# Cross-attention, self-attention and a mixture-of-experts layer with token routing

A Trainium2 kernel in raw Bass, and a series of changes to it. Each change is traced through the code, then its result is given.

The kernel runs three phases over 64 batches: cross-attention, self-attention, whose output projection works on 128-row tiles of two batches, and an expert layer over rows sorted by their routed expert. In the second phase each compute engine walks the same software pipeline of eight-way unrolled slots, in which slot s works on batch s and on earlier batches at fixed lags. The tensor engine writes scores, transposes and products into PSUM banks, the vector engine takes maxima and normalises, the scalar engine does exponentials and copies, and the pool engine does layer-norm arithmetic. Each queue runs its own program. Counting semaphores such as `f_o_psum`, `f_on`, `f_onT_psum` and `f_oT_done` order the engines and guard the reuse of double buffers and of shared banks.

## The inputs

The reference program's inputs, by name, type and shape:

~~~text
x: float32 [64, 64, 128]
ctx_1024: float32 [64, 64, 128]
L0_xattn_gamma_x: float32 [128]
L0_xattn_beta_x: float32 [128]
L0_xattn_gamma_l: float32 [128]
L0_xattn_beta_l: float32 [128]
L0_xattn_Wq: float32 [128, 512]
L0_xattn_Wkv: float32 [128, 1024]
L0_xattn_Wo: float32 [512, 128]
L0_ffn_ln1_g: float32 [128]
L0_ffn_ln1_b: float32 [128]
L0_ffn_ln2_g: float32 [128]
L0_ffn_ln2_b: float32 [128]
L0_ffn_wq: float32 [128, 128]
L0_ffn_bq: float32 [128]
L0_ffn_wk: float32 [128, 128]
L0_ffn_bk: float32 [128]
L0_ffn_wv: float32 [128, 128]
L0_ffn_bv: float32 [128]
L0_ffn_wo: float32 [128, 128]
L0_ffn_bo: float32 [128]
L0_ffn_gate_w: float32 [128, 8]
L0_ffn_gate_b: float32 [8]
L0_ffn_w1: float32 [8, 128, 512]
L0_ffn_b1: float32 [8, 512]
L0_ffn_w2: float32 [8, 512, 128]
L0_ffn_b2: float32 [8, 128]
~~~

## The kernel

This version passes the check below. Parts that the changes do not touch are left out, as marked.

~~~python
from contextlib import ExitStack
import numpy as np
import concourse.bass as bass
from concourse import mybir
F32 = mybir.dt.float32
I32 = mybir.dt.int32
U32 = mybir.dt.uint32
ALU = mybir.AluOpType
ACT = mybir.ActivationFunctionType
AX = mybir.AxisListType
P = 128
B, S, D = 64, 64, 128
XH, XD = 8, 64
PAIRS = XH // 2
FH, FD = 16, 8
QUADS = 4
E, F = 8, 512
FC = F // P
EPS = 1e-5
TILES = B // 2
GB = 4
GROUPS = B // GB
UN = 8
ITER = B // UN
N = B * S
BLOCKS = N // P + E - 1
ROW = 2 * D + 1
NOWHERE = float(1 << 20)
VW = 34
C_ID, C_COS, C_SIN, C_TRI, C_HH = 0, 128, 192, 256, 384
C_E8, C_BLK, C_TOK, C_LNM, C_LNA = 388, 396, 396 + BLOCKS, 397 + BLOCKS, 398 + BLOCKS
C_W = 399 + BLOCKS
R_GX, R_BX, R_GL, R_BL, R_BO, R_G2, R_B2, R_GATE, R_MB2 = 0, 1, 2, 3, 4, 5, 6, 7, 8
R_N = 8 + E
K_G1, K_B1, K_BQ, K_BK, K_BV0, K_BV1, K_G2, K_B2, K_MB1 = range(9)
K_N = K_MB1 + E * FC
# ... lines 37 to 54 left out
def build(nc, kv_rows, x_tiles, consts, rows, cols, proj_w, xo_w, ffn_w, moe_w1, moe_w2, out):
    with ExitStack() as ctx:
        def sb(name, shape, dt=F32):
            return ctx.enter_context(nc.sbuf_tensor(name, shape, dt))
        def psum(name):
            return ctx.enter_context(nc.psum_tensor(name, [P, 512], F32))
        def sem(name):
            return ctx.enter_context(nc.semaphore(name))
# ... lines 63 to 93 left out
        pr = [sb(f"pr{i}", [P, 512]) for i in range(2)]
        prT = [sb(f"prT{i}", [P, 512]) for i in range(2)]
        nmax = [sb(f"nmax{i}", [P, 8]) for i in range(2)]
        esum = [sb(f"esum{i}", [P, 8]) for i in range(2)]
# ... lines 98 to 102 left out
        kT = [sb(f"kT{i}", [P, GB * S]) for i in range(2)]
        vb = [sb(f"vb{i}", [P, GB * QUADS * VW]) for i in range(2)]
        df = kvn
        on = [sb(f"on{i}", [P, S]) for i in range(2)]
# ... lines 107 to 114 left out
        def over(t, a, b):
            return t[:, a:b]
# ... lines 117 to 131 left out
        NR = 6
# ... lines 133 to 139 left out
        sorted_rows = nc.dram_tensor("sorted_rows", [BLOCKS * P, ROW], F32).ap()
# ... lines 141 to 182 left out
        def valid(n, count):
            return not isinstance(n, int) or 0 <= n < count
        def wait(eng, s, value):
            if not isinstance(value, int) or value > 0:
                eng.wait_ge(s, value)
        def apart(eng):
            eng.nop(nofuse=True)
        def pipeline(eng, slot, first=1):
            for i in range(-1, first):
                for j in range(UN):
                    slot(i, j)
            with eng.Fori(first, ITER - 1) as i:
                for j in range(UN):
                    slot(i, j)
            for i in range(ITER - 1, ITER + 1):
                for j in range(UN):
                    slot(i, j)
        def group(t, b, w=D):
            return t[:, b * w:(b + 1) * w]
# ... lines 202 to 221 left out
        f_pT_done = sem("f_pT_done")
        f_o_psum = sem("f_o_psum")
        f_rec = sem("f_rec")
        f_on = sem("f_on")
        f_onT_psum = sem("f_onT_psum")
        f_oT_done = sem("f_oT_done")
        f_wo_psum = sem("f_wo_psum")
        xf_done = sem("xf_done")
        b_own = sem("b_own")
# ... lines 231 to 263 left out
        bS, bPT, bU, bO, bQ, bK, bX = bk[0:2], bk[2], bk[3], bk[4], bk[5], bk[6], bk[7]
        def t_of(i, j, lag):
            return (UN // 2) * i + (j - lag) // 2
        def payx(t, n):
            v = pay[:, bass.ds(t * ROW, n * ROW)]
            return v.rearrange("p (n w) -> p n w", w=ROW)[:, :, D:2 * D]
        def payh(t):
            return pay[:, bass.ds(t * ROW, D)]
        def expert(eng, n):
            return eng.value_load(eid[0:1, bass.ds(n, 1)], min_val=0, max_val=E - 1)
        def blocks_pipeline(eng, slot):
            for n in range(-2, 4):
                slot(n, n % 2)
            with eng.Fori(2, (BLOCKS - 1) // 2) as i:
                slot(2 * i, 0)
                slot(2 * i + 1, 1)
            for n in range(2 * ((BLOCKS - 1) // 2), BLOCKS + 4):
                slot(n, n % 2)
        block = ctx.enter_context(nc.Block())
        @block.sync
        def _(sp):
            sp.dma_start(cst[:], consts).then_inc(consts_in, 16)
            def load_kv(g, par):
                wait(sp, z_ready, g - 1)
                sp.dma_start(kvraw[par][:], kv_rows[:, bass.ts(g, GB * D)]).then_inc(kv_in[par], 16)
# ... lines 289 to 303 left out
            for n in range(BLOCKS):
                sp.dma_start(sorted_rows[n * P:(n + 1) * P, :], fillb[:]).then_inc(filled, 16)
            with sp.Fori(3, GROUPS // 2) as i:
                for par in range(2):
                    load_kv(2 * i + par, par)
            sp.wait_ge(sorted_out, 16 * TILES)
            def load_rows(n, r):
                wait(sp, m_y, n - NR + 1)
                wait(sp, m_ids, n - NR + 1)
                sp.dma_start(hr[r][:], sorted_rows[bass.ts(n, P), :]).then_inc(hr_in[r], 16)
# ... lines 314 to 321 left out
        def _(pool):
            pool.memset(negh[:], -0.5).then_inc(ones_set, 1)
            pool.memset(ones128[:], 1.0).then_inc(ones128_set, 1)
            for i in range(2):
                for p in range(PAIRS):
                    pool.memset(qbd[i][p][:], 0.0)
                pool.memset(vb[i][:], 0.0).then_inc(zeros_set, 1)
            n_set = 2
            for i in range(2):
                v = vb[i].rearrange("p (n w) -> p n w", w=VW)
                for h in range(2):
                    pool.wait_ge(zeros_set, n_set)
# ... lines 334 to 356 left out
            def ln_affine(g, par):
                pool.wait_ge(z_ready, g + 1)
                z = kvn[par].rearrange("p (b d) -> p b d", b=GB)
                pool.tensor_tensor(z, z, lng.rearrange("p (b d) -> p b d", b=1).to_broadcast([P, GB, D]),
                                   ALU.mult).then_inc(zg_own, 1)
                pool.wait_ge(zg_own, g + 1)
                pool.tensor_tensor(z, z, lnb.rearrange("p (b d) -> p b d", b=1).to_broadcast([P, GB, D]),
                                   ALU.add).then_inc(kvn_ready, 1)
            def rope_add(n, g, par, p):
                pool.wait_ge(rope_mul, n + 1)
                if p == 0:
                    wait(pool, s_psum, GB * (g - 1))
                dst = kk[par][p].rearrange("p (b k) -> p b k", b=GB)[:, :, 0:S]
                pool.tensor_tensor(dst, rc[p % 2].rearrange("p (b k) -> p b k", b=GB),
                                   rs[p % 2].rearrange("p (b k) -> p b k", b=GB), ALU.add).then_inc(rope_done, 1)
            def normalise(s, q):
                pool.wait_ge(recip_done, s + 1)
                pv = pr[q].rearrange("p (a k) -> p a k", a=PAIRS)
                pool.tensor_tensor(pv, pv, rsum[q][:, 0:PAIRS].rearrange("p (a k) -> p a k", k=1)
                                   .to_broadcast([P, PAIRS, P]), ALU.mult).then_inc(p_norm, 1)
            def slot(i, j):
                s, g, jj = UN * i + j, 2 * i + j // GB, j % GB
                if jj == 0 and valid(g + 2, GROUPS):
                    ln_scale(g + 2, j // GB)
                if valid(s, B):
                    normalise(s, j % 2)
                if valid(g + 1, GROUPS):
                    rope_add(GB * (g + 1) + jj, g + 1, (j // GB + 1) % 2, jj)
                if jj == 2 and valid(g + 2, GROUPS):
                    ln_affine(g + 2, j // GB)
            pipeline(pool, slot)
# ... lines 388 to 397 left out
            def a_bias(g):
                pool.wait_ge(a_h, 2 * g + 2)
                hv = payx(2 * g, 2)
                pool.tensor_tensor(hv, hv, rowb[:, R_BO * D:(R_BO + 1) * D].rearrange("p (b d) -> p b d", b=1)
                                   .to_broadcast([P, 2, D]), ALU.add).then_inc(a_res, 1)
            def b_scale(t, par):
                pool.wait_ge(b_mv, t + 1)
                wait(pool, b_z, t - 1)
                apart(pool)
                pool.tensor_scalar(vet[:], mvt[par][:, 1:2], 1.0, EPS, ALU.mult, ALU.add).then_inc(b_ve, 1)
                pool.wait_ge(b_ve, t + 1)
                pool.tensor_tensor(sct[par][:], vet[:], negh[:, 0:1], ALU.pow).then_inc(b_sc, 1)
# ... lines 410 to 419 left out
            def slot2(i, j):
                s, g, jj, par = UN * i + j, 2 * i + j // GB, j % GB, j // GB
                if jj == 0 and valid(g + 2, GROUPS):
                    a_scale(g + 2, par)
                if jj == 2 and valid(g + 2, GROUPS):
                    a_bias(g + 2)
                if j % 2 == 1 and valid(t_of(i, j, 5), TILES):
                    b_scale(t_of(i, j, 5), ((j - 5) // 2) % 2)
                if j % 2 == 1 and valid(t_of(i, j, 7), TILES):
                    b_affine(t_of(i, j, 7), ((j - 7) // 2) % 2)
            pool.wait_ge(x1_done, TILES)
            pipeline(pool, slot2, first=2)
            pool.wait_ge(b_sc, TILES)
            tokf = pay.rearrange("p (t w) -> p t w", w=ROW)[:, :, 2 * D]
            pool.iota(tokf, pattern=[[P, TILES]], base=0, channel_multiplier=1,
                      allow_small_or_imprecise_dtypes=True).then_inc(tok_set, 1)
            pool.wait_ge(tok_set, 1)
            pool.wait_ge(filled, 16 * BLOCKS)
# ... lines 438 to 454 left out
        def _(act):
# ... lines 456 to 461 left out
            def exps(s, q):
                act.wait_ge(max_done, s + 1)
                wait(act, pT_psum, s - 1)
                wait(act, recip_done, s - 1)
                for p in range(PAIRS):
                    last = act.activation(pr[q][:, p * P:(p + 1) * P], bS[q][:, p * P:(p + 1) * P], ACT.Exp,
                                          bias=nmax[q][:, p:p + 1], accum_out=esum[q][:, p:p + 1])
                last.then_inc(exp_done, 1)
# ... lines 470 to 481 left out
            def u_copy(s, i, j):
                act.wait_ge(u_psum, s + 1)
                t = s // 2 if isinstance(s, int) else (UN // 2) * i + (j - 1) // 2
                if j % 2 == 1:
                    wait(act, o_psum, t - 1)
                q = ((j - 1) // 2) % 2
                dst = uT[q].rearrange("p (h b q) -> p h b q", h=XH, b=2)[:, :, (j - 1) % 2, :]
                act.activation(dst, bU[:].rearrange("p (h q) -> p h q", h=XH), ACT.Copy).then_inc(u_done, 1)
            def kvT_copy(g, par):
                act.wait_ge(kvT_psum, g + 1)
                wait(act, qkl_psum, GB * (g - 1))
                wait(act, kxr_psum, GB * (g - 1))
                act.activation(kvT[par][:], bX[:], ACT.Copy).then_inc(kvT_ready, 1)
            def slot(i, j):
                s, g, jj = UN * i + j, 2 * i + j // GB, j % GB
                if valid(s, B):
                    exps(s, j % 2)
                if valid(g + 1, GROUPS):
                    queries(GB * (g + 1) + jj, g + 1, (j // GB + 1) % 2, jj)
                if valid(s - 1, B):
                    u_copy(s - 1, i, j)
                if jj == 3 and valid(g + 2, GROUPS):
                    kvT_copy(g + 2, j // GB)
            pipeline(act, slot)
            act.wait_ge(ffn_in, 32)
            def hnT_copy(g, par):
                act.wait_ge(hT_psum, g + 1)
                wait(act, v_psum, g - 1)
                act.activation(hnT[par], bk[4][:, 0:2 * P], ACT.Identity, scale=colv[:, K_G1:K_G1 + 1],
                               bias=colv[:, K_B1:K_B1 + 1]).then_inc(hnT_ready, 1)
            def v_copy(g, par):
                act.wait_ge(v_psum, g + 1)
                wait(act, f_o_psum, GB * (g - 1))
                src = bk[6][:, 0:2 * P].rearrange("p (c a w) -> p c a w", c=2, w=32)
                dst = vb[par].rearrange("p (c b a w) -> p c b a w", c=2, b=2, w=VW)
                for b in range(2):
                    for h in range(2):
                        last = act.activation(dst[64 * h:64 * h + 64, :, b, :, 16 * h:16 * h + 16],
                                              src[64 * b:64 * b + 64, :, :, 16 * h:16 * h + 16], ACT.Copy)
                last.then_inc(v_done, 1)
            def f_exps(s, q):
                act.wait_ge(f_sub, s + 1)
                wait(act, f_pT_psum, s - 1)
                act.activation(pr[q][:], df[q][:], ACT.Exp, scale=float(FD) ** -0.5).then_inc(f_exp, 1)
            def f_pT(s, q):
                act.wait_ge(f_pT_psum, s + 1)
                wait(act, f_o_psum, s - 1)
                act.activation(prT[q][:], bk[2][:], ACT.Copy).then_inc(f_pT_done, 1)
            def oT_copy(s, i, j):
                act.wait_ge(f_onT_psum, s + 1)
                jb = (j - 3) % 4
                if jb % 2 == 0:
                    wait(act, f_wo_psum, t_of(i, j, 3) - 1)
                for h in range(2):
                    last = act.activation(oT[jb // 2][64 * h:64 * h + 64, S * (jb % 2):S * (jb % 2) + S],
                                          bk[3][0:64, 256 + 64 * h:256 + 64 * h + 64], ACT.Identity,
                                          bias=colv[0:64, K_BV0 + h:K_BV0 + h + 1])
                last.then_inc(f_oT_done, 1)
            def gT_copy(t, q):
                act.wait_ge(gT_psum, t + 1)
                wait(act, lg_psum, t - 1)
                act.activation(gT[q][:], bk[7][:, 256:384], ACT.Identity, scale=colv[:, K_G2:K_G2 + 1],
                               bias=colv[:, K_B2:K_B2 + 1]).then_inc(gT_done, 1)
            def slot2(i, j):
                s, g, jj, par = UN * i + j, 2 * i + j // GB, j % GB, j // GB
                if valid(s - 2, B):
                    f_pT(s - 2, j % 2)
                if valid(s - 3, B):
                    oT_copy(s - 3, i, j)
                if valid(s, B):
                    f_exps(s, j % 2)
                if jj == 1 and valid(g + 1, GROUPS):
                    v_copy(g + 1, (par + 1) % 2)
                if jj == 3 and valid(g + 2, GROUPS):
                    hnT_copy(g + 2, par)
                if j % 2 == 1 and valid(t_of(i, j, 7), TILES):
                    gT_copy(t_of(i, j, 7), ((j - 7) // 2) % 2)
            pipeline(act, slot2, first=2)
            act.wait_ge(eid_ready, 1)
            def mid_copy(n, q):
                act.wait_ge(m_1_psum, n + 1)
                wait(act, m_T_psum, n - 1)
                act.activation(mid[q][:], bk[1 + q][:], ACT.Copy).then_inc(m_mid, 1)
            def relu_half(n, q):
                e = expert(act, n)
                act.wait_ge(m_T_psum, n + 1)
                wait(act, m_2_psum, n - 1)
                for c in (0, 1):
                    last = act.activation(mT[q][:, c * P:(c + 1) * P], bk[3][:, c * P:(c + 1) * P], ACT.Relu,
                                          bias=colv[:, bass.ds(e * FC + (K_MB1 + c), 1)])
                last.then_inc(m_T_act, 1)
            def slot3(n, q):
                if valid(n - 1, BLOCKS):
                    relu_half(n - 1, 1 - q)
                if valid(n, BLOCKS):
                    mid_copy(n, q)
            blocks_pipeline(act, slot3)
        @block.vector
        def _(dve):
            dve.wait_ge(consts_in, 16)
            def ln_stats(g, par):
                dve.wait_ge(kv_in[par], 16 * (half_up(g) + 1))
                wait(dve, mv_ready, g)
                for b in range(GB):
                    last = dve.bn_stats(st6[:, 6 * b:6 * b + 6], group(kvraw[par], b))
                last.then_inc(stats_own, 1)
                dve.wait_ge(stats_own, g + 1)
                wait(dve, sc_ready, g - 1)
                apart(dve)
                for b in range(GB):
                    last = dve.bn_aggr(mv[par][:, 2 * b:2 * b + 2], st6[:, 6 * b:6 * b + 6])
                last.then_inc(mv_ready, 1)
            def half_up(g):
                return g // 2 if isinstance(g, int) else g_half[0]
            g_half = [None]
            def ln_apply(g, par):
                dve.wait_ge(sc_ready, g + 1)
                wait(dve, kvT_psum, g - 1)
                wait(dve, kvu_ready, g - 1)
                for b in range(GB):
                    last = dve.tensor_scalar(group(kvn[par], b), group(kvraw[par], b), mv[par][:, 2 * b:2 * b + 1],
                                             sc[par][:, b:b + 1], ALU.subtract, ALU.mult)
                last.then_inc(z_ready, 1)
            def kvu_copy(g, par):
                dve.wait_ge(kvn_ready, g + 1)
                wait(dve, u_psum, GB * (g - 1))
                dve.tensor_copy(kvu[par][:], kvn[par][:]).then_inc(kvu_ready, 1)
            def row_max(s, q):
                dve.wait_ge(s_psum, s + 1)
                wait(dve, exp_done, s - 1)
                dve.tensor_reduce(nmax[q][:, 0:PAIRS], bS[q][:].rearrange("p (a k) -> p a k", a=PAIRS), AX.X,
                                  ALU.max, negate=True).then_inc(max_done, 1)
            def pT_copy(s, q):
                dve.wait_ge(pT_psum, s + 1)
                wait(dve, u_psum, s - 1)
                dve.tensor_copy(prT[q][:], bPT[:]).then_inc(pT_done, 1)
            def rope(n, p):
                dve.wait_ge(kxr_psum, n + 1)
# ... lines 620 to 626 left out
            def recip(s, q):
                dve.wait_ge(exp_done, s + 1)
                wait(dve, p_norm, s - 1)
                dve.reciprocal(rsum[q][:, 0:PAIRS], esum[q][:, 0:PAIRS]).then_inc(recip_done, 1)
            def residual(t):
                dve.wait_ge(o_psum, t + 1)
                if isinstance(t, int) and t == 0:
                    dve.wait_ge(x_in, 16)
                xt = x1[:, bass.ts(t, D)]
                dve.tensor_tensor(xt, bO[:, 0:D], xt, ALU.add).then_inc(x1_done, 1)
            def slot(i, j):
# ... lines 638 to 641 left out
                if valid(s - 1, B):
                    pT_copy(s - 1, (j - 1) % 2)
                if jj == 0 and valid(g, GROUPS):
                    kvu_copy(g, par)
                if jj == 0 and valid(g + 2, GROUPS):
                    ln_stats(g + 2, par)
                if jj == 1 and valid(g + 2, GROUPS):
                    ln_apply(g + 2, par)
                if valid(s, B):
                    recip(s, j % 2)
                if valid(g + 1, GROUPS):
                    rope(GB * (g + 1) + jj, jj)
                if j % 2 == 1 and valid(t_of(i, j, 3), TILES):
                    residual(t_of(i, j, 3))
            pipeline(dve, slot)
            dve.wait_ge(ffn_in, 32)
            dve.wait_ge(x1_done, TILES)
            dve.wait_ge(z_ready, GROUPS)
            def a_stats(g, par):
                wait(dve, a_mv, g)
# ... lines 662 to 681 left out
            def qk_copy(g, par):
                dve.wait_ge(qk_psum, g + 1)
                wait(dve, f_s_psum, GB * (g - 1))
                src = bk[5][:, 0:GB * S].rearrange("p (b q) -> p b q", b=GB)
                dst = qm[par].rearrange("p (b h q) -> p b h q", b=GB, h=4)
                for h in range(4):
                    dve.tensor_scalar(dst[:, :, h, :], src, colv[:, K_BQ:K_BQ + 1],
                                      cst[:, C_HH + h:C_HH + h + 1], ALU.add, ALU.mult)
                dve.tensor_scalar(kT[par][:], bk[5][:, GB * S:2 * GB * S], colv[:, K_BK:K_BK + 1], None,
                                  ALU.add).then_inc(qk_done, 1)
            def f_row_max(s, q):
                dve.wait_ge(f_s_psum, s + 1)
                sv = bS[q][:].rearrange("p (a k) -> p a k", a=8)
                wait(dve, f_sub, s - 1)
                dve.tensor_reduce(nmax[q][:], sv, AX.X, ALU.max, negate=True).then_inc(f_max, 1)
                dve.wait_ge(f_max, s + 1)
                wait(dve, f_exp, s - 1)
                dve.tensor_tensor(df[q].rearrange("p (a k) -> p a k", a=8), sv,
                                  nmax[q].rearrange("p (a k) -> p a k", k=1).to_broadcast([P, 8, S]),
                                  ALU.add).then_inc(f_sub, 1)
            def f_norm(s, q):
                dve.wait_ge(f_o_psum, s + 1)
                wait(dve, f_on, s - 1)
                ov = bk[3][:, 0:QUADS * VW].rearrange("p (a w) -> p a w", w=VW)
                rv = rsum[q].rearrange("p (a two) -> p a two", two=2)
                dve.reciprocal(rv, ov[:, :, 32:34]).then_inc(f_rec, 1)
                dve.wait_ge(f_rec, s + 1)
                wait(dve, f_onT_psum, s - 1)
                for h in range(2):
                    pp = slice(64 * h, 64 * h + 64)
                    last = dve.tensor_tensor(
                        on[q][pp, :].rearrange("p (a b d) -> p a b d", a=QUADS, b=2),
                        ov[pp, :, 0:32].rearrange("p a (b h d) -> p a b h d", b=2, h=2)[:, :, :, h, :],
                        rsum[q][pp, :].rearrange("p (a b d) -> p a b d", a=QUADS, d=1)
                        .to_broadcast([64, QUADS, 2, FD]), ALU.mult)
                last.then_inc(f_on, 1)
            def xf_add(t):
                dve.wait_ge(f_wo_psum, t + 1)
                if isinstance(t, int):
                    dve.wait_ge(a_res, t // 2 + 1)
                else:
                    dve.wait_ge(a_res, a_need[0])
                xv = payx(t, 1)[:, 0, :]
                dve.tensor_tensor(xv, bk[7][:, 0:D], xv, ALU.add).then_inc(xf_done, 1)
            a_need = [None]
            def b_stats(t, par):
                dve.wait_ge(xf_done, t + 1)
                wait(dve, b_mv, t)
                apart(dve)
                dve.bn_stats(st6t[:], payx(t, 1)[:, 0, :]).then_inc(b_own, 1)
                dve.wait_ge(b_own, t + 1)
                wait(dve, b_sc, t - 1)
                wait(dve, b_z, t - 1)
                apart(dve)
                dve.bn_aggr(mvt[par][:], st6t[:]).then_inc(b_mv, 1)
            def b_apply(t, par):
                dve.wait_ge(b_sc, t + 1)
                wait(dve, gT_psum, t - 1)
                wait(dve, b_g, t - 1)
                dve.tensor_scalar(hz[par][:], payx(t, 1)[:, 0, :], mvt[par][:, 0:1], sct[par][:, 0:1],
                                  ALU.subtract, ALU.mult).then_inc(b_z, 1)
            def lg_copy(t):
                dve.wait_ge(lg_psum, t + 1)
                dve.tensor_tensor(lg[:, bass.ts(t, E)], bk[7][:, 128:128 + E],
                                  rowb[:, R_GATE * D:R_GATE * D + E], ALU.add).then_inc(lg_done, 1)
            def slot2(i, j):
                s, g, jj, par = UN * i + j, 2 * i + j // GB, j % GB, j // GB
                if valid(s, B):
                    f_row_max(s, j % 2)
                if j % 2 == 0 and valid(t_of(i, j, 6), TILES):
                    b_apply(t_of(i, j, 6), ((j - 6) // 2) % 2)
                if j % 2 == 0 and valid(t_of(i, j, 8), TILES):
                    lg_copy(t_of(i, j, 8))
                if j % 2 == 1 and valid(t_of(i, j, 5), TILES):
                    t = t_of(i, j, 5)
                    a_need[0] = 2 * i + (j - 5) // 4 + 1
                    xf_add(t)
                if valid(s - 2, B):
                    f_norm(s - 2, j % 2)
                if jj == 0 and valid(g + 1, GROUPS):
                    qk_copy(g + 1, (par + 1) % 2)
                if j % 2 == 1 and valid(t_of(i, j, 5), TILES):
                    b_stats(t_of(i, j, 5), ((j - 5) // 2) % 2)
                if jj == 0 and valid(g + 2, GROUPS):
                    a_stats(g + 2, par)
                if jj == 2 and valid(g + 2, GROUPS):
                    a_apply(g + 2, par)
            pipeline(dve, slot2, first=2)
            steps = [0]
            def step(ins):
                steps[0] += 1
                ins.then_inc(route, 1)
                dve.wait_ge(route, steps[0])
            def te(t):
                return t.rearrange("p (t e) -> p t e", e=E)
            def over_e(t):
                return t.rearrange("p (t e) -> p t e", e=1).to_broadcast([P, TILES, E])
            def over_t(t):
                return t.rearrange("p (t e) -> p t e", t=1).to_broadcast([P, TILES, E])
            dve.wait_ge(lg_done, TILES)
            step(dve.tensor_reduce(rmx[:], te(lg[:]), AX.X, ALU.max))
            step(dve.tensor_tensor(te(ra), te(lg[:]), over_e(rmx[:]), ALU.is_ge))
            step(dve.tensor_tensor(te(rb), te(ra), over_t(cst[:, C_E8:C_E8 + E]), ALU.mult))
            step(dve.tensor_reduce(rmx[:], te(rb), AX.X, ALU.min))
            dve.tensor_tensor(te(oh[:]), over_t(cst[:, C_E8:C_E8 + E]), over_e(rmx[:]),
                              ALU.is_equal).then_inc(oh_ready, 1)
            dve.wait_ge(cnt_psum, 1)
            step(dve.tensor_copy(rcnt, bk[1][:, 0:TILES * E]))
            step(dve.tensor_copy(rpre, bk[0][:, 0:TILES * E]))
            src, dst, k = rcnt, ra, 1
            while k < TILES:
                dve.tensor_copy(dst[:, 0:k * E], src[:, 0:k * E])
                step(dve.tensor_tensor(dst[:, k * E:], src[:, k * E:], src[:, 0:(TILES - k) * E], ALU.add))
                src, dst, k = dst, (rb if dst is ra else ra), 2 * k
            total = src[:, (TILES - 1) * E:TILES * E]
            step(dve.tensor_scalar(sm8[0][:], total, float(P - 1), None, ALU.add))
# ... lines 798 to 801 left out
            while k < E:
                dve.tensor_copy(b[:, 0:k], a[:, 0:k])
                step(dve.tensor_tensor(b[:, k:E], a[:, k:E], a[:, 0:E - k], ALU.add))
                a, b, k = b, (sm8[3] if b is sm8[2] else sm8[2]), 2 * k
            step(dve.tensor_tensor(sm8[4][:], a[:], sm8[1][:], ALU.subtract))
            step(dve.tensor_scalar(sm8[5][:], sm8[4][:], float(P), None, ALU.mult))
# ... lines 808 to 821 left out
            def hT_copy(n, q):
                dve.wait_ge(m_hT_psum, n + 1)
                wait(dve, m_1_psum, n - 1)
                dve.tensor_copy(hT[q], bk[0][:, 0:P]).then_inc(m_hT, 1)
            def relu_half(n, q, e):
                dve.wait_ge(m_T_psum, n + 1)
                wait(dve, m_2_psum, n - 1)
                for c in (2, 3):
                    last = dve.tensor_scalar(mT[q][:, c * P:(c + 1) * P], bk[4][:, (c - 2) * P:(c - 1) * P],
                                             colv[:, bass.ds(e * FC + (K_MB1 + c), 1)], 0.0, ALU.add, ALU.max)
                last.then_inc(m_T_dve, 1)
            def result(n, q, r, e):
# ... lines 834 to 837 left out
                dve.wait_ge(m_yb, n + 1)
                sent = n // 2 if isinstance(n, int) else n_half[0]
                wait(dve, out_sent[q], 16 * sent)
                dve.tensor_copy(ids[q][:], hr[r][:, 2 * D:ROW]).then_inc(m_ids, 1)
                dve.tensor_tensor(ys[q], yb[q], hr[r][:, D:2 * D], ALU.add).then_inc(m_y, 1)
            n_half = [None]
            def slot3(n, k):
                e1 = expert(dve, n - 1) if valid(n - 1, BLOCKS) else None
                e2 = expert(dve, n - 2) if valid(n - 2, BLOCKS) else None
                if valid(n - 2, BLOCKS):
                    result(n - 2, k % 2, (k - 2) % NR, e2)
                if valid(n + 1, BLOCKS):
                    hT_copy(n + 1, (k + 1) % 2)
                if valid(n - 1, BLOCKS):
                    relu_half(n - 1, (k - 1) % 2, e1)
# ... lines 853 to 861 left out
        def _(pe):
# ... lines 863 to 868 left out
            for h in range(2):
                for p in range(PAIRS):
                    last = pe.matmul(bk[1 + h][:, p * D:(p + 1) * D], wvT[64 * h:64 * h + 64, p * P:(p + 1) * P],
                                     xo[64 * h:64 * h + 64, p * D:(p + 1) * D], start=True, stop=True)
                last.then_inc(wvo_ready, 1)
            pe.wait_ge(wvo_copied, 2)
            def kv_transposes(g, par):
                pe.wait_ge(kvn_ready, g + 1)
                wait(pe, kvT_ready, g)
                for b in range(GB):
                    last = pe.transpose(bX[:, b * P:(b + 1) * P], group(kvn[par], b), ident)
                last.then_inc(kvT_psum, 1)
            def project(n, g, par, p):
# ... lines 882 to 886 left out
                w = slice(p * P, (p + 1) * P)
                pe.matmul(bQ[:, 0:half], wq[:, w], kv[:, :, S:2 * S], start=True, stop=True)
                pe.matmul(bQ[:, half:2 * half], wk[:, w], kv[:, :, S:2 * S], start=True, stop=True).then_inc(qkl_psum, 1)
                wait(pe, rope_mul, n)
                pe.matmul(bK[:, 0:half], wk[:, w], kv[:, :, 0:S], start=True, stop=True)
                pe.matmul(bK[:, half:2 * half], wks[:, w], kv[:, :, 0:S], start=True, stop=True).then_inc(kxr_psum, 1)
            def scores(s, g, par, b, q):
                if b == 0:
                    pe.wait_ge(qkl_done, GB * (g + 1))
                    pe.wait_ge(rope_done, GB * (g + 1))
                wait(pe, exp_done, s - 1)
                for p in range(PAIRS):
                    last = pe.matmul(bS[q][:, p * P:(p + 1) * P], qbd[par][p][:, b * P:(b + 1) * P],
                                     kk[par][p][:, b * P:(b + 1) * P], start=True, stop=True)
                last.then_inc(s_psum, 1)
            def p_transposes(s, q):
                pe.wait_ge(p_norm, s + 1)
                wait(pe, pT_done, s)
                for p in range(PAIRS):
                    last = pe.transpose(bPT[:, p * P:(p + 1) * P], pr[q][:, p * P:(p + 1) * P], ident)
                last.then_inc(pT_psum, 1)
            def values(s, g, par, b, q):
                pe.wait_ge(pT_done, s + 1)
                pe.wait_ge(kvu_ready, g + 1)
                wait(pe, u_done, s)
                pe.matmul(bU[:], group(kvu[par], b), prT[q][:], start=True, stop=True).then_inc(u_psum, 1)
            def outputs(t, q):
                pe.wait_ge(u_done, 2 * t + 2)
                wait(pe, x1_done, t)
                for h in range(XH):
                    col = ((h % 2) * PAIRS + h // 2) * D
                    last = pe.matmul(bO[:, 0:D], uT[q][:, h * P:(h + 1) * P], wvo[:, col:col + D],
                                     start=(h == 0), stop=(h == XH - 1))
                last.then_inc(o_psum, 1)
            def slot(i, j):
# ... lines 922 to 924 left out
                if valid(s - 1, B):
                    p_transposes(s - 1, (j - 1) % 2)
                if valid(g + 1, GROUPS):
                    project(GB * (g + 1) + jj, g + 1, (par + 1) % 2, jj)
                if valid(s - 1, B):
                    gp = g if jj else g - 1
                    values(s - 1, gp, par if jj else (par + 1) % 2, (jj - 1) % GB, (j - 1) % 2)
                if j % 2 == 1 and valid(t_of(i, j, 3), TILES):
                    outputs(t_of(i, j, 3), ((j - 3) // 2) % 2)
                if jj == 3 and valid(g + 2, GROUPS):
                    kv_transposes(g + 2, par)
            pipeline(pe, slot)
# ... lines 937 to 940 left out
            def h_transposes(g, par):
                pe.wait_ge(a_z, 2 * g + 2)
                wait(pe, hnT_ready, g)
                for b in range(2):
                    last = pe.transpose(bk[4][:, b * P:(b + 1) * P], h2z[par][:, b * D:(b + 1) * D], ident)
                last.then_inc(hT_psum, 1)
            def qk(g, par):
                pe.wait_ge(hnT_ready, g + 1)
                wait(pe, qk_done, g)
                pe.matmul(bk[5][:, 0:GB * S], fwq, hnT[par], start=True, stop=True)
                pe.matmul(bk[5][:, GB * S:2 * GB * S], fwk, hnT[par], start=True, stop=True).then_inc(qk_psum, 1)
            def v(g, par):
                wait(pe, v_done, g)
                for b in range(2):
                    last = pe.matmul(bk[6][:, b * P:(b + 1) * P], hnT[par][:, b * P:(b + 1) * P], fwv,
                                     start=True, stop=True)
                last.then_inc(v_psum, 1)
            def f_scores_wait(s, g, b):
                if b == 0:
                    pe.wait_ge(qk_done, g + 1)
                wait(pe, f_sub, s - 1)
            def f_scores_quad(s, par, b, q, a):
                if a:
                    pe.wait_ge(f_quad, (QUADS - 1) * s + a)
                pp = slice(32 * a, 32 * a + 32)
                for k in range(2):
                    last = pe.matmul(bS[q][:, (2 * a + k) * S:(2 * a + k + 1) * S],
                                     qm[par][pp, (2 * b + k) * P:(2 * b + k + 1) * P],
                                     kT[par][pp, b * S:(b + 1) * S], start=True, stop=True)
                last.then_inc(f_quad if a < QUADS - 1 else f_s_psum, 1)
            def f_transposes_wait(s):
                pe.wait_ge(f_exp, s + 1)
                wait(pe, f_pT_done, s)
            def f_transpose(s, q, a):
                last = pe.transpose(bk[2][:, a * P:(a + 1) * P], pr[q][:, a * P:(a + 1) * P], ident)
                if a == QUADS - 1:
                    last.then_inc(f_pT_psum, 1)
            def f_values(s, g, par, b, q):
                pe.wait_ge(f_pT_done, s + 1)
                pe.wait_ge(v_done, g + 1)
                wait(pe, f_on, s)
                wait(pe, f_oT_done, s)
                for a in range(QUADS):
                    n = b * QUADS + a
                    last = pe.matmul(bk[3][:, a * VW:(a + 1) * VW], prT[q][:, a * P:(a + 1) * P],
                                     vb[par][:, n * VW:(n + 1) * VW], start=True, stop=True)
                last.then_inc(f_o_psum, 1)
            def on_transpose(s, q):
                pe.wait_ge(f_on, s + 1)
                wait(pe, f_oT_done, s)
                apart(pe)
                pe.transpose(bk[3][0:64, 256:384], on[q][:], ident).then_inc(f_onT_psum, 1)
            def wo(t, q):
                pe.wait_ge(f_oT_done, 2 * t + 2)
                wait(pe, xf_done, t)
                wait(pe, lg_done, t - 1)
                pe.matmul(bk[7][:, 0:D], oT[q][:], fwo, start=True, stop=True).then_inc(f_wo_psum, 1)
            def g_transpose(t, q):
                pe.wait_ge(b_z, t + 1)
                if valid(t + 1, TILES):
                    pe.wait_ge(xf_done, t + 2)
                else:
                    pe.wait_ge(lg_done, t)
                wait(pe, gT_done, t)
                pe.transpose(bk[7][:, 256:384], hz[q][:], ident).then_inc(gT_psum, 1)
            def gate(t, q):
                pe.wait_ge(gT_done, t + 1)
                wait(pe, lg_done, t)
                pe.matmul(bk[7][:, 128:128 + E], gT[q][:], gatew, start=True, stop=True).then_inc(lg_psum, 1)
            def slot2(i, j):
                s, g, jj, par = UN * i + j, 2 * i + j // GB, j % GB, j // GB
                if valid(s, B):
                    f_scores_wait(s, g, jj)
                for a in range(QUADS):
                    if valid(s, B):
                        f_scores_quad(s, par, jj, j % 2, a)
                    if a == 0 and valid(s - 2, B):
                        f_transposes_wait(s - 2)
                    if valid(s - 2, B):
                        f_transpose(s - 2, j % 2, a)
                if valid(s - 3, B):
                    on_transpose(s - 3, (j - 3) % 2)
                if jj == 0 and valid(g + 1, GROUPS):
                    qk(g + 1, (par + 1) % 2)
                if jj == 1 and valid(g + 1, GROUPS):
                    v(g + 1, (par + 1) % 2)
                if j % 2 == 1 and valid(t_of(i, j, 5), TILES):
                    wo(t_of(i, j, 5), ((j - 5) // 2) % 2)
                if jj == 3 and valid(g + 2, GROUPS):
                    h_transposes(g + 2, par)
                if j % 2 == 0 and valid(t_of(i, j, 8), TILES):
                    gate(t_of(i, j, 8), ((j - 8) // 2) % 2)
                if valid(s - 2, B):
                    old = jj < 2
                    f_values(s - 2, g - 1 if old else g, (par + old) % 2, (jj - 2) % GB, j % 2)
                if j % 2 == 1 and valid(t_of(i, j, 7), TILES):
                    g_transpose(t_of(i, j, 7), ((j - 7) // 2) % 2)
            pipeline(pe, slot2, first=2)
            pe.wait_ge(oh_ready, 1)
            pe.matmul(bk[0][:, 0:TILES * E], cst[:, C_TRI:C_TRI + P], oh[:], start=True, stop=True)
            pe.wait_ge(ones128_set, 1)
            pe.matmul(bk[1][:, 0:TILES * E], ones128[:], oh[:], start=True, stop=True).then_inc(cnt_psum, 1)
            pe.wait_ge(moe_in, 32)
            pe.wait_ge(eid_ready, 1)
            def rows_transpose(n, r):
                pe.wait_ge(hr_in[r], 16 * turn(n))
                wait(pe, m_hT, n)
                pe.transpose(bk[0][:, 0:P], hr[r][:, 0:D], ident).then_inc(m_hT_psum, 1)
            def turn(n):
                return n // NR + 1 if isinstance(n, int) else n_turn[0]
            n_turn = [None]
            def layer1(n, q, e):
                pe.wait_ge(m_hT, n + 1)
                wait(pe, m_mid, n - 1)
                pe.matmul(bk[1 + q][:], hT[q], w1s[:, bass.ds(e * F, F)], start=True, stop=True).then_inc(m_1_psum, 1)
            def mid_transposes(n, q):
                pe.wait_ge(m_mid, n + 1)
                wait(pe, m_T_act, n)
                wait(pe, m_T_dve, n)
                for c in range(FC):
                    last = pe.transpose(bk[3 + c // 2][:, (c % 2) * P:(c % 2 + 1) * P], mid[q][:, c * P:(c + 1) * P], ident)
                last.then_inc(m_T_psum, 1)
            def layer2(n, q, e):
                pe.wait_ge(m_T_act, n + 1)
                pe.wait_ge(m_T_dve, n + 1)
                wait(pe, m_yb, n - 1)
                for c in range(FC):
                    last = pe.matmul(bk[5 + q][:, 0:D], mT[q][:, c * P:(c + 1) * P],
                                     w2s[:, bass.ds(e * (FC * D) + c * D, D)], start=(c == 0), stop=(c == FC - 1))
                last.then_inc(m_2_psum, 1)
            def slot3(n, k):
                e0 = expert(pe, n) if valid(n, BLOCKS) else None
                e1 = expert(pe, n - 1) if valid(n - 1, BLOCKS) else None
                if valid(n + 1, BLOCKS):
                    rows_transpose(n + 1, (k + 1) % NR)
# ... lines 1076 to 1089 left out
def kernel(x, ctx_1024, L0_xattn_gamma_x, L0_xattn_beta_x, L0_xattn_gamma_l, L0_xattn_beta_l, L0_xattn_Wq,
# ... lines 1091 to 1120 left out
    args = {k: nc.dram_tensor(k, v.shape, F32, kind="ExternalInput").ap() for k, v in arrays.items()}
    out = nc.dram_tensor("out", [N, D], F32, kind="ExternalOutput").ap()
# ... lines 1123 to 1126 left out
~~~

## The check

Each version is built for the chip and then run in the instruction-level simulator with its race detector on. The run must end, and the outputs must be finite and agree with the reference within bounds. A version can fail by a data race (a PSUM bank conflict among them), a semaphore race, a deadlock, NaN or inf, wrong values, a read of memory that it has not written, or a refusal by the build. The simulator fills memory that was never written with NaN and refuses most reads of bytes that still belong to an earlier tile.

## Change 1, to the kernel above

~~~diff
--- before.py
+++ after.py
@@ -546,8 +546,6 @@
                 s, g, jj, par = UN * i + j, 2 * i + j // GB, j % GB, j // GB
                 if valid(s - 2, B):
                     f_pT(s - 2, j % 2)
-                if valid(s - 3, B):
-                    oT_copy(s - 3, i, j)
                 if valid(s, B):
                     f_exps(s, j % 2)
                 if jj == 1 and valid(g + 1, GROUPS):
@@ -556,6 +554,8 @@
                     hnT_copy(g + 2, par)
                 if j % 2 == 1 and valid(t_of(i, j, 7), TILES):
                     gT_copy(t_of(i, j, 7), ((j - 7) // 2) % 2)
+                if valid(s - 3, B):
+                    oT_copy(s - 3, i, j)
             pipeline(act, slot2, first=2)
             act.wait_ge(eid_ready, 1)
             def mid_copy(n, q):
@@ -746,6 +746,8 @@
                                   rowb[:, R_GATE * D:R_GATE * D + E], ALU.add).then_inc(lg_done, 1)
             def slot2(i, j):
                 s, g, jj, par = UN * i + j, 2 * i + j // GB, j % GB, j // GB
+                if valid(s - 3, B):
+                    f_norm(s - 3, (j - 3) % 2)
                 if valid(s, B):
                     f_row_max(s, j % 2)
                 if j % 2 == 0 and valid(t_of(i, j, 6), TILES):
@@ -756,8 +758,6 @@
                     t = t_of(i, j, 5)
                     a_need[0] = 2 * i + (j - 5) // 4 + 1
                     xf_add(t)
-                if valid(s - 2, B):
-                    f_norm(s - 2, j % 2)
                 if jj == 0 and valid(g + 1, GROUPS):
                     qk_copy(g + 1, (par + 1) % 2)
                 if j % 2 == 1 and valid(t_of(i, j, 5), TILES):
@@ -975,16 +975,17 @@
                 last = pe.transpose(bk[2][:, a * P:(a + 1) * P], pr[q][:, a * P:(a + 1) * P], ident)
                 if a == QUADS - 1:
                     last.then_inc(f_pT_psum, 1)
-            def f_values(s, g, par, b, q):
+            def f_values_wait(s, g):
                 pe.wait_ge(f_pT_done, s + 1)
                 pe.wait_ge(v_done, g + 1)
                 wait(pe, f_on, s)
                 wait(pe, f_oT_done, s)
-                for a in range(QUADS):
-                    n = b * QUADS + a
-                    last = pe.matmul(bk[3][:, a * VW:(a + 1) * VW], prT[q][:, a * P:(a + 1) * P],
-                                     vb[par][:, n * VW:(n + 1) * VW], start=True, stop=True)
-                last.then_inc(f_o_psum, 1)
+            def f_values(s, par, b, q, a):
+                n = b * QUADS + a
+                last = pe.matmul(bk[3][:, a * VW:(a + 1) * VW], prT[q][:, a * P:(a + 1) * P],
+                                 vb[par][:, n * VW:(n + 1) * VW], start=True, stop=True)
+                if a == QUADS - 1:
+                    last.then_inc(f_o_psum, 1)
             def on_transpose(s, q):
                 pe.wait_ge(f_on, s + 1)
                 wait(pe, f_oT_done, s)
@@ -1011,6 +1012,7 @@
                 s, g, jj, par = UN * i + j, 2 * i + j // GB, j % GB, j // GB
                 if valid(s, B):
                     f_scores_wait(s, g, jj)
+                old = jj < 3
                 for a in range(QUADS):
                     if valid(s, B):
                         f_scores_quad(s, par, jj, j % 2, a)
@@ -1018,8 +1020,10 @@
                         f_transposes_wait(s - 2)
                     if valid(s - 2, B):
                         f_transpose(s - 2, j % 2, a)
-                if valid(s - 3, B):
-                    on_transpose(s - 3, (j - 3) % 2)
+                    if a == 0 and valid(s - 3, B):
+                        f_values_wait(s - 3, g - 1 if old else g)
+                    if valid(s - 3, B):
+                        f_values(s - 3, (par + old) % 2, (jj - 3) % GB, (j - 3) % 2, a)
                 if jj == 0 and valid(g + 1, GROUPS):
                     qk(g + 1, (par + 1) % 2)
                 if jj == 1 and valid(g + 1, GROUPS):
@@ -1030,11 +1034,10 @@
                     h_transposes(g + 2, par)
                 if j % 2 == 0 and valid(t_of(i, j, 8), TILES):
                     gate(t_of(i, j, 8), ((j - 8) // 2) % 2)
-                if valid(s - 2, B):
-                    old = jj < 2
-                    f_values(s - 2, g - 1 if old else g, (par + old) % 2, (jj - 2) % GB, j % 2)
                 if j % 2 == 1 and valid(t_of(i, j, 7), TILES):
                     g_transpose(t_of(i, j, 7), ((j - 7) // 2) % 2)
+                if valid(s - 3, B):
+                    on_transpose(s - 3, (j - 3) % 2)
             pipeline(pe, slot2, first=2)
             pe.wait_ge(oh_ready, 1)
             pe.matmul(bk[0][:, 0:TILES * E], cst[:, C_TRI:C_TRI + P], oh[:], start=True, stop=True)
~~~

The change moves f_values and f_norm one slot later, interleaves f_values with the score quads, and puts on_transpose and oT_copy at the end of their slots. Two things are to be checked: whether the f_o_psum count that v_copy awaits at jj == 1 is reachable without an oT_copy queued behind it, and whether f_values picks the vb parity and block of batch s - 3.

At i = 0, j = 5 the scalar slot calls `v_copy(g + 1, (par + 1) % 2)` for group 2. Its `wait(act, f_o_psum, GB * (g - 1))` asks for 4, one increment for each of batches 0 to 3. f_values of batch 3 now sits in tensor slot 6, where `wait(pe, f_oT_done, s)` asks for 3. oT_copy of batches 0 and 1 ends scalar slots 3 and 4, but oT_copy of batch 2 ends slot 5, behind that v_copy.

The Trainium skill's PSUM page states that the ScalarE queue is strict FIFO. So v_copy(2) needs f_values(3), f_values(3) needs oT_copy(2), and oT_copy(2) needs v_copy(2) to leave the queue. `f_o_psum` stays at 3 and `f_oT_done` at 2.

For the buffer choice, `old = jj < 3` picks group g - 1 at jj 0 to 2, and `(jj - 3) % GB` is the batch's place in its group. Slot 6 gives vb[0], block 3, which is right for batch 3. Those matmuls are never issued, and the run cannot end.

Verdict: it deadlocks.

Result: the version deadlocked.

~~~text
DeadlockException: Deadlock detected!
simulate(): machine quiescent with 47 timeline(s) still parked — deadlock:
  core 0 I-137: parked on SemWait { wait: SyncWait { sync_type: semaphore, id: 190, ant_name: Some("sorted_out"), wait_mode: sem_ge_imm, wait_value: Some(512), wait_reg: None }, receive_overhead_ns: 0 }
  core 0 I-1667: parked on SemWait { wait: SyncWait { sync_type: semaphore, id: 163, ant_name: Some("f_o_psum"), wait_mode: sem_ge_imm, wait_value: Some(4), wait_reg: None }, receive_overhead_ns: 8 }
  core 0 I-1668: parked on DeviceAcquire { device: Engine { engine: Activation, component: WAIT_STAGE }, role: OTHER, parts: DeviceParts { mask: 65535, mode: 0 } }
  core 0 I-1669: parked on DeviceAcquire { device: Engine { engine: Activation, component: WAIT_STAGE }, role: OTHER, parts: DeviceParts { mask: 65535, mode: 0 } }
[cut]
~~~

## Change 2, to the kernel above

~~~diff
--- before.py
+++ after.py
@@ -546,8 +546,6 @@
                 s, g, jj, par = UN * i + j, 2 * i + j // GB, j % GB, j // GB
                 if valid(s - 2, B):
                     f_pT(s - 2, j % 2)
-                if valid(s - 3, B):
-                    oT_copy(s - 3, i, j)
                 if valid(s, B):
                     f_exps(s, j % 2)
                 if jj == 1 and valid(g + 1, GROUPS):
@@ -556,6 +554,10 @@
                     hnT_copy(g + 2, par)
                 if j % 2 == 1 and valid(t_of(i, j, 7), TILES):
                     gT_copy(t_of(i, j, 7), ((j - 7) // 2) % 2)
+                if valid(s - 3, B):
+                    oT_copy(s - 3, i, j)
+                if jj == 2 and valid(g + 1, GROUPS):
+                    v_copy(g + 1, (par + 1) % 2)
             pipeline(act, slot2, first=2)
             act.wait_ge(eid_ready, 1)
             def mid_copy(n, q):
@@ -746,6 +748,8 @@
                                   rowb[:, R_GATE * D:R_GATE * D + E], ALU.add).then_inc(lg_done, 1)
             def slot2(i, j):
                 s, g, jj, par = UN * i + j, 2 * i + j // GB, j % GB, j // GB
+                if valid(s - 3, B):
+                    f_norm(s - 3, (j - 3) % 2)
                 if valid(s, B):
                     f_row_max(s, j % 2)
                 if j % 2 == 0 and valid(t_of(i, j, 6), TILES):
@@ -756,8 +760,6 @@
                     t = t_of(i, j, 5)
                     a_need[0] = 2 * i + (j - 5) // 4 + 1
                     xf_add(t)
-                if valid(s - 2, B):
-                    f_norm(s - 2, j % 2)
                 if jj == 0 and valid(g + 1, GROUPS):
                     qk_copy(g + 1, (par + 1) % 2)
                 if j % 2 == 1 and valid(t_of(i, j, 5), TILES):
@@ -975,16 +977,17 @@
                 last = pe.transpose(bk[2][:, a * P:(a + 1) * P], pr[q][:, a * P:(a + 1) * P], ident)
                 if a == QUADS - 1:
                     last.then_inc(f_pT_psum, 1)
-            def f_values(s, g, par, b, q):
+            def f_values_wait(s, g):
                 pe.wait_ge(f_pT_done, s + 1)
                 pe.wait_ge(v_done, g + 1)
                 wait(pe, f_on, s)
                 wait(pe, f_oT_done, s)
-                for a in range(QUADS):
-                    n = b * QUADS + a
-                    last = pe.matmul(bk[3][:, a * VW:(a + 1) * VW], prT[q][:, a * P:(a + 1) * P],
-                                     vb[par][:, n * VW:(n + 1) * VW], start=True, stop=True)
-                last.then_inc(f_o_psum, 1)
+            def f_values(s, par, b, q, a):
+                n = b * QUADS + a
+                last = pe.matmul(bk[3][:, a * VW:(a + 1) * VW], prT[q][:, a * P:(a + 1) * P],
+                                 vb[par][:, n * VW:(n + 1) * VW], start=True, stop=True)
+                if a == QUADS - 1:
+                    last.then_inc(f_o_psum, 1)
             def on_transpose(s, q):
                 pe.wait_ge(f_on, s + 1)
                 wait(pe, f_oT_done, s)
@@ -1011,6 +1014,7 @@
                 s, g, jj, par = UN * i + j, 2 * i + j // GB, j % GB, j // GB
                 if valid(s, B):
                     f_scores_wait(s, g, jj)
+                old = jj < 3
                 for a in range(QUADS):
                     if valid(s, B):
                         f_scores_quad(s, par, jj, j % 2, a)
@@ -1018,8 +1022,10 @@
                         f_transposes_wait(s - 2)
                     if valid(s - 2, B):
                         f_transpose(s - 2, j % 2, a)
-                if valid(s - 3, B):
-                    on_transpose(s - 3, (j - 3) % 2)
+                    if a == 0 and valid(s - 3, B):
+                        f_values_wait(s - 3, g - 1 if old else g)
+                    if valid(s - 3, B):
+                        f_values(s - 3, (par + old) % 2, (jj - 3) % GB, (j - 3) % 2, a)
                 if jj == 0 and valid(g + 1, GROUPS):
                     qk(g + 1, (par + 1) % 2)
                 if jj == 1 and valid(g + 1, GROUPS):
@@ -1030,11 +1036,10 @@
                     h_transposes(g + 2, par)
                 if j % 2 == 0 and valid(t_of(i, j, 8), TILES):
                     gate(t_of(i, j, 8), ((j - 8) // 2) % 2)
-                if valid(s - 2, B):
-                    old = jj < 2
-                    f_values(s - 2, g - 1 if old else g, (par + old) % 2, (jj - 2) % GB, j % 2)
                 if j % 2 == 1 and valid(t_of(i, j, 7), TILES):
                     g_transpose(t_of(i, j, 7), ((j - 7) // 2) % 2)
+                if valid(s - 3, B):
+                    on_transpose(s - 3, (j - 3) % 2)
             pipeline(pe, slot2, first=2)
             pe.wait_ge(oh_ready, 1)
             pe.matmul(bk[0][:, 0:TILES * E], cst[:, C_TRI:C_TRI + P], oh[:], start=True, stop=True)
~~~

The change delays f_values and f_norm by one slot, moves on_transpose and oT_copy to the slot end, and adds a v_copy call at jj == 2. Two things are to be checked: whether v_done rises exactly once per group over all v_copy calls, and whether every v_copy's f_o_psum wait can be met without an oT_copy that follows it on the scalar queue.

The scalar slot calls `v_copy(g + 1, (par + 1) % 2)` under `if jj == 1` and again under `if jj == 2`, and each call ends in `last.then_inc(v_done, 1)`. Group 0 gets its calls at i = -1, j = 5 and j = 6, both into vb[0]. In each, `wait(act, f_o_psum, GB * (g - 1))` has the value -4 and emits nothing. What remains is `act.wait_ge(v_psum, g + 1)` with 1, which the first call already passed.

So four copies follow four copies into the same bytes, and no semaphore orders the second set after the first set's writes. That is a data race on vb[0]. Both sets copy the same bk[6] values, so this overlap alone breaks the detector's rule rather than the data. `v_done` also rises twice per group.

The second place holds another fault. In slot 5, v_copy(2) needs `f_o_psum` at 4, f_values(3) needs `f_oT_done` at 3, and oT_copy(2) is queued behind that v_copy. This circle comes seven slots after the repeated copy, so the race is met first.

Verdict: it fails with a data race.

Result: the version failed with a data race.

~~~text
RaceCondition: Single-core race (core 0)
WRITE(vb0) without proper synchronization with prior op WRITE(vb0) which is Activation instruction #533, but this WRITE is only synchronized with Activation instructions through #532.
Prior Instruction I-1619 : ACT Activation wait:S[v_psum]>=1 out=[dt.float32@vb0_set:[[544, 64], [272, 2], [34, 4], [1, 16]]] in=[dt.float32@bank6_set:[[512, 64], [32, 8], [1, 16]], 0, 1, 0] func=ActivationFunctionType.Copy 
Current Instruction I-1624 : ACT Activation wait:S[v_psum]>=1 out=[dt.float32@vb0_set:[[544, 64], [272, 2], [34, 4], [1, 16]]] in=[dt.float32@bank6_set:[[512, 64], [32, 8], [1, 16]], 0, 1, 0] func=ActivationFunctionType.Copy 
~~~

## Change 3, to the kernel above

~~~diff
--- before.py
+++ after.py
@@ -546,16 +546,16 @@
                 s, g, jj, par = UN * i + j, 2 * i + j // GB, j % GB, j // GB
                 if valid(s - 2, B):
                     f_pT(s - 2, j % 2)
-                if valid(s - 3, B):
-                    oT_copy(s - 3, i, j)
                 if valid(s, B):
                     f_exps(s, j % 2)
-                if jj == 1 and valid(g + 1, GROUPS):
-                    v_copy(g + 1, (par + 1) % 2)
                 if jj == 3 and valid(g + 2, GROUPS):
                     hnT_copy(g + 2, par)
                 if j % 2 == 1 and valid(t_of(i, j, 7), TILES):
                     gT_copy(t_of(i, j, 7), ((j - 7) // 2) % 2)
+                if valid(s - 3, B):
+                    oT_copy(s - 3, i, j)
+                if jj == 2 and valid(g + 1, GROUPS):
+                    v_copy(g + 1, (par + 1) % 2)
             pipeline(act, slot2, first=2)
             act.wait_ge(eid_ready, 1)
             def mid_copy(n, q):
@@ -746,6 +746,8 @@
                                   rowb[:, R_GATE * D:R_GATE * D + E], ALU.add).then_inc(lg_done, 1)
             def slot2(i, j):
                 s, g, jj, par = UN * i + j, 2 * i + j // GB, j % GB, j // GB
+                if valid(s - 3, B):
+                    f_norm(s - 3, (j - 3) % 2)
                 if valid(s, B):
                     f_row_max(s, j % 2)
                 if j % 2 == 0 and valid(t_of(i, j, 6), TILES):
@@ -975,16 +977,17 @@
                 last = pe.transpose(bk[2][:, a * P:(a + 1) * P], pr[q][:, a * P:(a + 1) * P], ident)
                 if a == QUADS - 1:
                     last.then_inc(f_pT_psum, 1)
-            def f_values(s, g, par, b, q):
+            def f_values_wait(s, g):
                 pe.wait_ge(f_pT_done, s + 1)
                 pe.wait_ge(v_done, g + 1)
                 wait(pe, f_on, s)
                 wait(pe, f_oT_done, s)
-                for a in range(QUADS):
-                    n = b * QUADS + a
-                    last = pe.matmul(bk[3][:, a * VW:(a + 1) * VW], prT[q][:, a * P:(a + 1) * P],
-                                     vb[par][:, n * VW:(n + 1) * VW], start=True, stop=True)
-                last.then_inc(f_o_psum, 1)
+            def f_values(s, par, b, q, a):
+                n = b * QUADS + a
+                last = pe.matmul(bk[3][:, a * VW:(a + 1) * VW], prT[q][:, a * P:(a + 1) * P],
+                                 vb[par][:, n * VW:(n + 1) * VW], start=True, stop=True)
+                if a == QUADS - 1:
+                    last.then_inc(f_o_psum, 1)
             def on_transpose(s, q):
                 pe.wait_ge(f_on, s + 1)
                 wait(pe, f_oT_done, s)
@@ -1011,6 +1014,7 @@
                 s, g, jj, par = UN * i + j, 2 * i + j // GB, j % GB, j // GB
                 if valid(s, B):
                     f_scores_wait(s, g, jj)
+                old = jj < 3
                 for a in range(QUADS):
                     if valid(s, B):
                         f_scores_quad(s, par, jj, j % 2, a)
@@ -1018,11 +1022,13 @@
                         f_transposes_wait(s - 2)
                     if valid(s - 2, B):
                         f_transpose(s - 2, j % 2, a)
-                if valid(s - 3, B):
-                    on_transpose(s - 3, (j - 3) % 2)
+                    if a == 0 and valid(s - 3, B):
+                        f_values_wait(s - 3, g - 1 if old else g)
+                    if valid(s - 3, B):
+                        f_values(s - 3, (par + old) % 2, (jj - 3) % GB, (j - 3) % 2, a)
                 if jj == 0 and valid(g + 1, GROUPS):
                     qk(g + 1, (par + 1) % 2)
-                if jj == 1 and valid(g + 1, GROUPS):
+                if jj == 2 and valid(g + 1, GROUPS):
                     v(g + 1, (par + 1) % 2)
                 if j % 2 == 1 and valid(t_of(i, j, 5), TILES):
                     wo(t_of(i, j, 5), ((j - 5) // 2) % 2)
@@ -1030,11 +1036,10 @@
                     h_transposes(g + 2, par)
                 if j % 2 == 0 and valid(t_of(i, j, 8), TILES):
                     gate(t_of(i, j, 8), ((j - 8) // 2) % 2)
-                if valid(s - 2, B):
-                    old = jj < 2
-                    f_values(s - 2, g - 1 if old else g, (par + old) % 2, (jj - 2) % GB, j % 2)
                 if j % 2 == 1 and valid(t_of(i, j, 7), TILES):
                     g_transpose(t_of(i, j, 7), ((j - 7) // 2) % 2)
+                if valid(s - 3, B):
+                    on_transpose(s - 3, (j - 3) % 2)
             pipeline(pe, slot2, first=2)
             pe.wait_ge(oh_ready, 1)
             pe.matmul(bk[0][:, 0:TILES * E], cst[:, C_TRI:C_TRI + P], oh[:], start=True, stop=True)
~~~

The change interleaves f_values of batch s - 3 with the score quads, adds f_norm(s - 3) at the vector slot's start, and moves v, v_copy, on_transpose and oT_copy later. Two things are to be checked: whether f_norm runs once per batch, so that f_rec and f_on count batches, and whether v fills bk[6] at jj == 2 before v_copy reads it.

`f_norm(s - 3, (j - 3) % 2)` now opens the vector slot, and `f_norm(s - 2, j % 2)` still stands after xf_add. Batch 0 is normalised in slot 2 and again in slot 3, both times with q = 0. The first call writes rsum[0], then its two multiplies read it. The second call waits for `f_o_psum` at 1, already reached, and `wait(dve, f_on, s - 1)` has the value -1 and emits nothing.

Its `dve.reciprocal` therefore overwrites rsum[0] with no wait on the multiplies that read it, which is a data race. Its `dve.wait_ge(f_rec, s + 1)` is also already met, and the Trainium skill's VectorE page says the drain does not make such a same-engine read safe. Further on, `f_on` reaches 2 from batch 0 alone, which is the count on_transpose(1) awaits. The second reciprocal comes before that.

At the other place, v(g + 1) waits for `v_done` at g + 1, and its last matmul takes `v_psum` to g + 2, the value v_copy(g + 1) awaits. bk[6] is filled in time; rsum[0] is the fault.

Verdict: it fails with a data race.

Result: the version failed with a data race.

~~~text
RaceCondition: Single-core race (core 0)
WRITE(rsum0) without proper synchronization with prior op READ(rsum0) which is DVE instruction #598, but this WRITE is only synchronized with DVE instructions through #597.
Prior Instruction I-2951 : DVE TensorTensor wait:S[f_rec]>=1 out=[dt.float32@on0_set:[[64, 64], [1, 64]]] in=[dt.float32@bank3_set:[[512, 64], [34, 4], [16, 2], [1, 8]], dt.float32@rsum0_set:[[8, 64], [1, 8], [0, 8]]] op=AluOpType.mult 
Current Instruction I-2960 : DVE Reciprocal wait:S[f_o_psum]>=1 out=[dt.float32@rsum0_set:[[8, 128], [1, 8]]] in=[dt.float32@bank3_set+32:[[512, 128], [34, 4], [1, 2]]]  update:S[f_rec]++1
~~~

## Change 4, to the kernel above

~~~diff
--- before.py
+++ after.py
@@ -529,9 +529,9 @@
                 act.activation(prT[q][:], bk[2][:], ACT.Copy).then_inc(f_pT_done, 1)
             def oT_copy(s, i, j):
                 act.wait_ge(f_onT_psum, s + 1)
-                jb = (j - 3) % 4
+                jb = (j - 4) % 4
                 if jb % 2 == 0:
-                    wait(act, f_wo_psum, t_of(i, j, 3) - 1)
+                    wait(act, f_wo_psum, t_of(i, j, 4) - 1)
                 for h in range(2):
                     last = act.activation(oT[jb // 2][64 * h:64 * h + 64, S * (jb % 2):S * (jb % 2) + S],
                                           bk[3][0:64, 256 + 64 * h:256 + 64 * h + 64], ACT.Identity,
@@ -544,18 +544,18 @@
                                bias=colv[:, K_B2:K_B2 + 1]).then_inc(gT_done, 1)
             def slot2(i, j):
                 s, g, jj, par = UN * i + j, 2 * i + j // GB, j % GB, j // GB
+                if valid(s - 4, B):
+                    oT_copy(s - 4, i, j)
                 if valid(s - 2, B):
                     f_pT(s - 2, j % 2)
-                if valid(s - 3, B):
-                    oT_copy(s - 3, i, j)
                 if valid(s, B):
                     f_exps(s, j % 2)
-                if jj == 1 and valid(g + 1, GROUPS):
-                    v_copy(g + 1, (par + 1) % 2)
                 if jj == 3 and valid(g + 2, GROUPS):
                     hnT_copy(g + 2, par)
-                if j % 2 == 1 and valid(t_of(i, j, 7), TILES):
-                    gT_copy(t_of(i, j, 7), ((j - 7) // 2) % 2)
+                if j % 2 == 0 and valid(t_of(i, j, 8), TILES):
+                    gT_copy(t_of(i, j, 8), ((j - 8) // 2) % 2)
+                if jj == 2 and valid(g + 1, GROUPS):
+                    v_copy(g + 1, (par + 1) % 2)
             pipeline(act, slot2, first=2)
             act.wait_ge(eid_ready, 1)
             def mid_copy(n, q):
~~~

The change runs oT_copy one slot later at the slot's start, gT_copy one slot later, and v_copy at the end of jj == 2. Two things are to be checked: whether f_values and on_transpose get their f_oT_done counts without a circular wait through the scalar queue, and whether gT_copy fills the gT buffer of gate's tile with no other bk[7] access overlapping its read.

f_values(k) runs in tensor slot k + 2 and waits for `f_oT_done` at k, so for oT_copy(k - 1), now first in scalar slot k + 3. That copy needs on_transpose(k - 1), issued before f_values(k) in the same tensor slot. Ahead of it, scalar slot k + 2 holds f_pT(k), f_exps(k + 2) and in some slots hnT_copy or gT_copy, which rest on transposes and scores issued before f_values(k). With k = 4g it also holds v_copy(g + 1), which needs f_values(k - 1); the oT_copy(k - 2) that this requires opens that very scalar slot. on_transpose(k) asks for the same count k, so no wait closes a circle.

gT_copy(t) runs in scalar slot 2t + 8 with buffer t % 2, the one gate(t) reads, and `wait(act, lg_psum, t - 1)` protects gate(t - 2). Before g_transpose(t), wo(t + 1) waited for `lg_done` at t, and g_transpose itself for `xf_done` at t + 2; for the last tile `b_z` and `lg_done` serve. The next tensor write to bk[7] is gate(t), behind `pe.wait_ge(gT_done, t + 1)`. The read has the bank alone.

Verdict: it passes the check.

Result: the version passed the check.

## Change 5, to the kernel above

~~~diff
--- before.py
+++ after.py
@@ -546,16 +546,16 @@
                 s, g, jj, par = UN * i + j, 2 * i + j // GB, j % GB, j // GB
                 if valid(s - 2, B):
                     f_pT(s - 2, j % 2)
-                if valid(s - 3, B):
-                    oT_copy(s - 3, i, j)
                 if valid(s, B):
                     f_exps(s, j % 2)
-                if jj == 1 and valid(g + 1, GROUPS):
-                    v_copy(g + 1, (par + 1) % 2)
                 if jj == 3 and valid(g + 2, GROUPS):
                     hnT_copy(g + 2, par)
                 if j % 2 == 1 and valid(t_of(i, j, 7), TILES):
                     gT_copy(t_of(i, j, 7), ((j - 7) // 2) % 2)
+                if valid(s - 3, B):
+                    oT_copy(s - 3, i, j)
+                if jj == 2 and valid(g + 1, GROUPS):
+                    v_copy(g + 1, (par + 1) % 2)
             pipeline(act, slot2, first=2)
             act.wait_ge(eid_ready, 1)
             def mid_copy(n, q):
@@ -746,6 +746,8 @@
                                   rowb[:, R_GATE * D:R_GATE * D + E], ALU.add).then_inc(lg_done, 1)
             def slot2(i, j):
                 s, g, jj, par = UN * i + j, 2 * i + j // GB, j % GB, j // GB
+                if valid(s - 3, B):
+                    f_norm(s - 3, (j - 3) % 2)
                 if valid(s, B):
                     f_row_max(s, j % 2)
                 if j % 2 == 0 and valid(t_of(i, j, 6), TILES):
@@ -756,8 +758,6 @@
                     t = t_of(i, j, 5)
                     a_need[0] = 2 * i + (j - 5) // 4 + 1
                     xf_add(t)
-                if valid(s - 2, B):
-                    f_norm(s - 2, j % 2)
                 if jj == 0 and valid(g + 1, GROUPS):
                     qk_copy(g + 1, (par + 1) % 2)
                 if j % 2 == 1 and valid(t_of(i, j, 5), TILES):
@@ -975,16 +975,17 @@
                 last = pe.transpose(bk[2][:, a * P:(a + 1) * P], pr[q][:, a * P:(a + 1) * P], ident)
                 if a == QUADS - 1:
                     last.then_inc(f_pT_psum, 1)
-            def f_values(s, g, par, b, q):
+            def f_values_wait(s, g):
                 pe.wait_ge(f_pT_done, s + 1)
                 pe.wait_ge(v_done, g + 1)
                 wait(pe, f_on, s)
                 wait(pe, f_oT_done, s)
-                for a in range(QUADS):
-                    n = b * QUADS + a
-                    last = pe.matmul(bk[3][:, a * VW:(a + 1) * VW], prT[q][:, a * P:(a + 1) * P],
-                                     vb[par][:, n * VW:(n + 1) * VW], start=True, stop=True)
-                last.then_inc(f_o_psum, 1)
+            def f_values(s, par, b, q, a):
+                n = b * QUADS + a
+                last = pe.matmul(bk[3][:, a * VW:(a + 1) * VW], prT[q][:, a * P:(a + 1) * P],
+                                 vb[par][:, n * VW:(n + 1) * VW], start=True, stop=True)
+                if a == QUADS - 1:
+                    last.then_inc(f_o_psum, 1)
             def on_transpose(s, q):
                 pe.wait_ge(f_on, s + 1)
                 wait(pe, f_oT_done, s)
@@ -1011,6 +1012,7 @@
                 s, g, jj, par = UN * i + j, 2 * i + j // GB, j % GB, j // GB
                 if valid(s, B):
                     f_scores_wait(s, g, jj)
+                old = jj < 3
                 for a in range(QUADS):
                     if valid(s, B):
                         f_scores_quad(s, par, jj, j % 2, a)
@@ -1018,8 +1020,10 @@
                         f_transposes_wait(s - 2)
                     if valid(s - 2, B):
                         f_transpose(s - 2, j % 2, a)
-                if valid(s - 3, B):
-                    on_transpose(s - 3, (j - 3) % 2)
+                    if a == 0 and valid(s - 3, B):
+                        f_values_wait(s - 3, g - 1 if old else g)
+                    if valid(s - 3, B):
+                        f_values(s - 3, (par + old) % 2, (jj - 3) % GB, (j - 3) % 2, a)
                 if jj == 0 and valid(g + 1, GROUPS):
                     qk(g + 1, (par + 1) % 2)
                 if jj == 1 and valid(g + 1, GROUPS):
@@ -1030,11 +1034,10 @@
                     h_transposes(g + 2, par)
                 if j % 2 == 0 and valid(t_of(i, j, 8), TILES):
                     gate(t_of(i, j, 8), ((j - 8) // 2) % 2)
-                if valid(s - 2, B):
-                    old = jj < 2
-                    f_values(s - 2, g - 1 if old else g, (par + old) % 2, (jj - 2) % GB, j % 2)
                 if j % 2 == 1 and valid(t_of(i, j, 7), TILES):
                     g_transpose(t_of(i, j, 7), ((j - 7) // 2) % 2)
+                if valid(s - 3, B):
+                    on_transpose(s - 3, (j - 3) % 2)
             pipeline(pe, slot2, first=2)
             pe.wait_ge(oh_ready, 1)
             pe.matmul(bk[0][:, 0:TILES * E], cst[:, C_TRI:C_TRI + P], oh[:], start=True, stop=True)
~~~

The change delays f_values and f_norm by one slot, interleaves f_values with the score quads, and moves on_transpose, oT_copy and v_copy to slot ends, v_copy at jj == 2. Two things are to be checked: whether v_copy's f_o_psum wait depends only on oT_copy calls queued before it, and whether bk[3] passes in order through f_values, f_norm, on_transpose and oT_copy for each batch.

`v_copy(g + 1, (par + 1) % 2)` now runs once per group, in scalar slot 4g + 2, and asks for `f_o_psum` at 4g. The last of those increments is f_values(4g - 1) in tensor slot 4g + 2. Its `wait(pe, f_oT_done, s)` asks for 4g - 1, so for oT_copy(4g - 2), which ended scalar slot 4g + 1. It also needs f_pT(4g - 1), at the head of that slot, and `v_done` at g. All of these stand ahead of v_copy in the scalar queue. oT_copy(4g - 1), just before v_copy, needs on_transpose(4g - 1), which follows f_values(4g - 1) and asks nothing of v_copy.

For bk[3], `last.then_inc(f_o_psum, 1)` fires only at `a == QUADS - 1`, and the Trainium skill's TensorE page states that matmuls complete in program order, so one count covers all four. f_norm(k) waits for `f_o_psum` at k + 1, on_transpose(k) for `f_on` at k + 1, oT_copy(k) for `f_onT_psum` at k + 1, and f_values(k + 1) for `f_oT_done` at k + 1. Each batch passes the bank on in that order.

Verdict: it passes the check.

Result: the version passed the check.
